# A change to a kernel

A Trainium2 kernel in raw Bass. Each change is traced through the code before it is run; then its result is given, and at the end why.

## The kernel

This version passes the check below. Parts that the changes do not touch are left out, as marked.

~~~python
import math
from contextlib import ExitStack
import concourse.bass as bass
from concourse import mybir
F32, F16, BF16 = mybir.dt.float32, mybir.dt.float16, mybir.dt.bfloat16
I32, U32 = mybir.dt.int32, mybir.dt.uint32
ACT = mybir.ActivationFunctionType
ALU = mybir.AluOpType
AX = mybir.AxisListType
P = 128
B, S, D = 4, 2048, 256
H, HD = 16, 16
E, F = 8, 512
T = B * S
C = 128
STEPS = S // C
KC = D // P
VC = HD + 1
HC = H // KC
PAIRS = H // 2
STACK = 3 * 2 * HD
FC = F // P
MT = 256
# ... lines 24 to 34 left out
C_POW, C_LN, C_PAD, C_TOKEN, C_END = 280, 284, 285, 287, 287 + STEPS * B
H_TRI, H_ONES, H_END = 0, 128, 256
B_IDENT, B_MASK, B_BLOCK, B_END = 0, P, P + C, P + C + KC * HC * VC
def constants():
# ... lines 39 to 49 left out
    f[:, C_TOKEN:] = p[:, None] + (C * np.arange(STEPS)[:, None] + S * np.arange(B)).reshape(-1)
# ... lines 51 to 55 left out
    b[:, B_MASK:B_MASK + C] = np.where(p[:, None] <= p, 0.0, -1e30)
    b[:, B_BLOCK:] = np.tile(np.repeat(p[:, None] // HD == np.arange(HC), VC, axis=1), (1, KC))
    return f, h, b
def build(nc, x, wqkvo, bqk, bv, bo, rw, w1, b1, w2, b2, cf, ch, cb, out):
    qk_dram = nc.dram_tensor("qk_parts", (2, 2, 4, P, B * C), F16, kind="Internal").ap()
    xg_dram = nc.dram_tensor("expert_in", (ROWS, ROW), F32, kind="Internal").ap()
    x_steps = x.rearrange("(b i p) d -> i p b d", b=B, p=C)
    out_steps = out[0:T].rearrange("(b i p) d -> i p b d", b=B, p=C)
    with ExitStack() as ctx:
        def sem(name):
            return ctx.enter_context(nc.semaphore(name))
        def sb(name, shape, dt, where=ctx):
            return where.enter_context(nc.sbuf_tensor(name, shape, dt))
        def ps(name):
            return ctx.enter_context(nc.psum_tensor(name, [P, 512], F32))
        w1s = sb("w1s", [P, 2, E * KC, F], F16)
        was = sb("was", [P, 2, 4, KC, D], F16)
        cfs = sb("cfs", [P, C_END], F32)
# ... lines 74 to 79 left out
        att = ExitStack()
        kst = sb("kst", [P, 2, PAIRS, B * C], F16, att)
        qst = sb("qst", [P, 2, PAIRS, 2, B * C], F16, att)
        ahl = sb("ahl", [P, 2, 2, H * C], F16, att)
        vhl = sb("vhl", [P, 2, 2, B, H * VC], F16, att)
        v = sb("v", [P, 2, B, H, VC], F32, att)
        qf = sb("qf", [P, 2, 2, B * C], F32, att)
        kf = sb("kf", [P, 2, B * C], F32, att)
        qkhl = sb("qkhl", [P, 2, 4, B * C], F16, att)
# ... lines 89 to 93 left out
        rws = sb("rws", [P, KC, E], F32, att)
# ... lines 95 to 102 left out
        mv2 = sb("mv2", [P, B, 2], F32, att)
        ve2 = sb("ve2", [P, B], F32, att)
        rs2 = sb("rs2", [P, B], F32, att)
        xn = sb("xn", [P, B, D], F32, att)
        xT = sb("xT", [P, 2, KC, B * C], F16, att)
        et = sb("et", [P, 2, B * C], F32, att)
        lt = sb("lt", [P, 2, B * C], F32, att)
        kn = sb("kn", [P, B, D], F32, att)
        state = sb("state", [P, B, KC, HC * VC], F32, att)
        ut = sb("ut", [P, KC * HC * VC], F32, att)
        rden = sb("rden", [P, 2, H], F32, att)
        at = sb("at", [P, D], F32, att)
# ... lines 115 to 121 stand in the diff
        ixf = sb("ixf", [P, B, 2], F32, att)
        pd = sb("pd", [P, 2, B], F32, att)
        oh = sb("oh", [P, B, 2, E], F32, att)
        cnt = sb("cnt", [P, B, E], F16, att)
        ctmp = sb("ctmp", [P, E], F16, att)
        carry = sb("carry", [P, E], F16, att)
        pos = sb("pos", [P, B, E], F32, att)
        sel = sb("sel", [P, B, 2, E], F32, att)
        slf = sb("slf", [P, 2 * B], F32, att)
        cur = sb("cur", [P, 2, 2 * B], I32, att)
        tiles_f = sb("tiles_f", [P, 3, E], F32, att)
        tiles_i = sb("tiles_i", [P, E], I32, att)
# ... lines 134 to 140 left out
        token_col = xn2[:].bitcast(I32)
# ... lines 142 to 146 left out
        gT = sb("gT", [P, 2, 2, KC * MT], F16, moe)
# ... lines 148 to 150 left out
        either = sb("either", [P, 2, 2], F32, moe)
        row_prob = sb("row_prob", [P, NT, 2], F32, moe)
        row_token = sb("row_token", [P, NT, 2], I32, moe)
        to_token = sb("to_token", [P, 2, 2], I32, moe)
        moe.close()
        pF = [ps("pF0"), ps("pF1")]
        pS = [ps("pS0"), ps("pS1")]
        pO = ps("pO")
        pA = ps("pA")
        pU = ps("pU")
        pR = ps("pR")
        ident = cfs[:, C_IDENT:C_IDENT + P]
# ... lines 163 to 171 stand in the diff
        wsplit_hi = sem("wsplit_hi")
        wsplit_lo = sem("wsplit_lo")
        bias_prep = sem("bias_prep")
        ones_set = sem("ones_set")
        zero_set = sem("zero_set")
        qst_zero = sem("qst_zero")
        pads_set, pads_out = sem("pads_set"), sem("pads_out")
        x_in = sem("x_in")
        ln1_st, ln1_mv, ln1_ve, ln1_rs = sem("ln1_st"), sem("ln1_mv"), sem("ln1_ve"), sem("ln1_rs")
        ln2_st, ln2_mv, ln2_ve, ln2_rs = sem("ln2_st"), sem("ln2_mv"), sem("ln2_ve"), sem("ln2_rs")
        xn_done, xr_in, xr_done = sem("xn_done"), sem("xr_in"), sem("xr_done")
# ... lines 183 to 193 left out
        xn2_done, xn2T_ps, xn2T_done, lg_ps = sem("xn2_done"), sem("xn2T_ps"), sem("xn2T_done"), sem("lg_ps")
        rt = sem("rt")
        top_gap, top_exp = sem("top_gap"), sem("top_exp")
        cnt_done, carry_done, pos_ps = sem("cnt_done"), sem("carry_done"), sem("pos_ps")
        slot_done = sem("slot_done")
        scat_out = [sem("scat_out0"), sem("scat_out1")]
        tot_ps, tail_done, tail_out, tab = sem("tot_ps"), sem("tail_done"), sem("tail_out"), sem("tab")
        TAB = 14
        RT = 11
        def front_of(j, c):
            return 2 * j + c, j + c // 2
# ... lines 205 to 211 stand in the diff
                    body(j, c)
            for c in range(LOOP1, END):
                body(0, c)
        def real(j, c):
            return not isinstance(j, int) or 0 <= c < STEPS
        xg_in = [sem("xg_in0"), sem("xg_in1")]
        w2_in = [sem(f"w2_in{n}") for n in range(E // 2)]
        b2_in, w2_hi, w2_lo = sem("b2_in"), sem("w2_hi"), sem("w2_lo")
        gt_ps, gt_hi, gt_lo, h_ps = sem("gt_ps"), sem("gt_hi"), sem("gt_lo"), sem("h_ps")
        gelu, g_hi, g_lo, y_ps = sem("gelu"), sem("g_hi"), sem("g_lo"), sem("y_ps")
        which, meta, y_biased, y_done = sem("which"), sem("meta"), sem("y_biased"), sem("y_done")
# ... lines 223 to 225 left out
        rows_T = [pR, pF[0]]
        hidden = [pS, [pO, pA]]
        y_bank = [pU, pF[1]]
        def tiles(engine, body, first=-2):
            for c in range(first, 2):
                body(0, c)
            with engine.Fori(0, (NT - 5) // 2) as j:
                for c in (2, 3):
                    body(j, c)
            for c in range(2 + (NT - 5) // 2 * 2, NT):
                body(0, c)
        def is_tile(j, c):
            return not isinstance(j, int) or 0 <= c < NT
        def feature_rows(m, par):
            return qf[:, par, m] if m < 2 else kf[:, m - 2]
        def carry_wait(engine):
            engine.sem_inc(passed[engine.engine], 1)
        block = ctx.enter_context(nc.Block())
# ... lines 244 to 250 stand in the diff
            sp.dma_start(bos[:], bo.partition_broadcast(P)).then_inc(consts_in, 16)
# ... lines 252 to 261 stand in the diff
                if ro:
                    sp.wait_ge(x1_done, 4 * r + 4)
                    sp.dma_start(out_steps[bass.ds(r, 1)].rearrange("i p b d -> p (i b) d"), x1[:]).then_inc(x1_out, 16)
                if fr:
                    par = c % 2
                    sp.dma_start(xr[:, par], x_steps[bass.ds(i, 1)].rearrange("i p b d -> p (i b) d")).then_inc(xr_in, 16)
                    sp.wait_ge(qk_hi, 4 * i + 4)
                    sp.wait_ge(qk_lo, 4 * i + 4)
                    if c >= 2:
                        sp.wait_ge(stack_in[par], 144 * (j + c // 2))
                    sp.dma_start(qk_dram[par].rearrange("h m p n -> p (h m) n"),
# ... lines 273 to 276 left out
                    else:
                        sp.wait_ge(wsplit_lo, 4)
                        sp.wait_ge(qst_zero, 2)
                    rows = qk_dram[par].rearrange("h (t k) p n -> h t (k p) n", t=2)
                    for part in range(3):
# ... lines 282 to 284 left out
                        for e in range(2):
                            r0 = 2 * HD * part + HD * e
                            sp.dma_start(qst[r0:r0 + HD, par, :, e], src[e]).then_inc(stack_in[par], 16)
                if fr and nx:
# ... lines 289 to 296 left out
                if c == STEPS:
                    for n in range(W2Q):
                        sp.wait_ge(*((sc_ps, 16 * STEPS) if n < W2Q // 2 else (o_ps, 4 * STEPS)))
                        sp.dma_start(w2raw[:, n * W2E:(n + 1) * W2E].rearrange("p e f d -> p (e f d)"),
                                     w2[:, n * W2E * FC * D:(n + 1) * W2E * FC * D]).then_inc(w2_in[n], 16)
                    sp.wait_ge(u_ps, 4 * STEPS)
                    sp.dma_start(b2s[:].rearrange("p e d -> p (e d)"), b2.partition_broadcast(P)).then_inc(b2_in, 16)
            iterations(sp, body)
# ... lines 305 to 311 left out
            for n in range(2):
                sp.wait_ge(scat_out[n], 128 * STEPS // 2)
# ... lines 314 to 316 left out
                    return
                row = sp.value_load(table[0:1, 0, bass.ds(t, 1)], min_val=0, max_val=ROWS - MT)
                if c >= 2:
                    sp.wait_ge(gt_ps, t - 1)
                    sp.wait_ge(meta, t - 1)
                sp.dma_start(xg[:, c % 2], xg_dram[bass.ds(row, MT), :].rearrange("(s p) d -> p s d", p=P)).then_inc(xg_in[c % 2], 16)
            tiles(sp, load, 0)
        @block.tensor
        def _(pe):
            def split3(out, lhs, rhs, n, first=True):
                terms = [(a, b_, k) for a, b_ in ((0, 0), (0, 1), (1, 0)) for k in range(n)]
# ... lines 328 to 339 stand in the diff
                    if k == 0:
                        pe.wait_ge(xn_done, 4 * i + 4)
                    if c >= 1:
                        pe.wait_ge(v_done, 2 * i - 1 + k)
                    for b in range(B):
                        mm = nc.tensor.transpose(pF[k][:, b * C:(b + 1) * C], xn[:, b, k * P:(k + 1) * P], ident)
                    mm.then_inc(xT_ps, 1)
                def project(m):
                    if m == 0:
                        pe.wait_ge(xT_lo, 2 * i + 2)
                        if c == 0:
# ... lines 351 to 354 left out
                    split3(pF[m % 2][:], lambda a, k: was[:, a, w, k, k0:k0 + P], lambda a, k: xT[:, a, k], KC).then_inc(qk_ps, 1)
                def values(n):
                    pe.wait_ge(qk_lin, 4 * i + 3 + n)
                    for b in (2 * n, 2 * n + 1):
                        mm = split3(pF[n][:, (b % 2) * D:(b % 2 + 1) * D], lambda a, k: xT[:, a, k, b * C:(b + 1) * C],
                                    lambda a, k: was[:, a, 2, k], KC)
                    mm.then_inc(v_ps, 1)
                def k_rows(n):
# ... lines 363 to 368 left out
                    for b in (2 * n, 2 * n + 1):
                        for k in range(KC):
                            c0 = (b % 2) * D + k * P
                            mm = nc.tensor.transpose(pU[:, c0:c0 + P], kf[:, k, b * C:(b + 1) * C], ident)
                    mm.then_inc(kn_ps, 1)
                def scores(b, n):
# ... lines 375 to 379 left out
                    o = pS[n % 2]
                    nc.tensor.matmul(o[:], ident16, mask16, start=True, stop=False, skip_group_check=True)
                    for e in range(2):
                        pr = 2 * n + e
                        mm = nc.tensor.matmul(o[:, e * 2 * C:(e + 1) * 2 * C], kst[0:STACK, sp_, pr, b * C:(b + 1) * C],
                                              qst[0:STACK, sp_, pr, :, b * C:(b + 1) * C], start=False, stop=(e == 1),
                                              skip_group_check=True)
                    mm.then_inc(sc_ps, 1)
                def attend(b):
# ... lines 389 to 395 left out
                    for k in range(KC):
                        nc.tensor.matmul(pO[:, k * HC * VC:(k + 1) * HC * VC], qf[:, sp_, k, b * C:(b + 1) * C], state[:, b, k],
# ... lines 398 to 400 left out
                    for h in range(H):
                        for a, b_ in ((0, 0), (0, 1), (1, 0)):
                            mm = nc.tensor.matmul(pO[:, h * VC:(h + 1) * VC], ahl[:, b % 2, a, h * C:(h + 1) * C],
                                                  vhl[:, sp_, b_, b, h * VC:(h + 1) * VC], start=False,
                                                  stop=(h == H - 1 and a == 1), skip_group_check=True)
                    mm.then_inc(o_ps, 1)
# ... lines 407 to 409 left out
                    for k in range(KC):
                        mm = nc.tensor.matmul(pU[:, k * HC * VC:(k + 1) * HC * VC], kn[:, b, k * P:(k + 1) * P],
                                              v[:, sp_, b, k * HC:(k + 1) * HC].rearrange("p h c -> p (h c)"), start=True, stop=True)
                    mm.then_inc(u_ps, 1)
                def out_transpose(s, b):
                    g = 4 * s + b
                    pe.wait_ge(at_done, g + 1)
                    for k in range(KC):
                        mm = nc.tensor.transpose(pA[:, k * C:(k + 1) * C], at[:, k * P:(k + 1) * P], ident)
                    mm.then_inc(aT_ps, 1)
                def out_project(s, b):
                    g = 4 * s + b
                    pe.wait_ge(aT_lo, g + 1)
                    if not (first_s and b == 0):
                        pe.wait_ge(x1_done, g)
# ... lines 425 to 442 stand in the diff
                    pe.wait_ge(cnt_done, q + 1)
                    if c != 3:
                        pe.wait_ge(carry_done, q)
                    else:
                        pe.wait_ge(zero_set, 2)
                    o = pR[:, POS:POS + B * E]
                    nc.tensor.matmul(o, chs[:, H_TRI:H_TRI + P], cnt[:].rearrange("p b e -> p (b e)"), start=True, stop=False,
                                     skip_group_check=True)
                    for d in range(1, B):
                        nc.tensor.matmul(o[:, d * E:], chs[:, H_ONES:H_ONES + P],
                                         cnt[:, 0:B - d].rearrange("p b e -> p (b e)"), start=False, stop=False,
                                         skip_group_check=True)
                    nc.tensor.matmul(o, chs[:, H_ONES:H_ONES + P], carry[:].unsqueeze(1).to_broadcast([P, B, E]), start=False,
                                     stop=True, skip_group_check=True).then_inc(pos_ps, 1)
                if fr:
                    x_transposes(0)
# ... lines 459 to 464 stand in the diff
                if bk:
# ... lines 466 to 471 stand in the diff
                    scores(0, 2)
                if ro:
                    out_project(r, 3)
                if fr:
# ... lines 476 to 482 stand in the diff
                if bk:
                    attend(0)
                    scores(1, 1)
                if fr:
                    project(3)
                if bk:
                    out_transpose(s, 0)
                    scores(1, 2)
                if ro:
                    route_transpose(0)
                if bk:
                    scores(1, 3)
                    out_project(s, 0)
                if ro:
                    route_logits(0)
                    route_transpose(1)
# ... lines 499 to 502 left out
                if ro:
                    route_logits(1)
                    route_transpose(2)
                if fr:
                    values(0)
# ... lines 508 to 510 left out
                if ro:
                    route_logits(2)
                    route_transpose(3)
                if bk:
                    scores(2, 3)
                    out_project(s, 1)
                    scores(3, 0)
                    attend(2)
                    scores(3, 1)
                if ro:
                    route_logits(3)
                if bk:
                    out_transpose(s, 2)
                    scores(3, 2)
                    out_project(s, 2)
                    scores(3, 3)
                if fr:
# ... lines 528 to 533 stand in the diff
            pe.wait_ge(slot_done, STEPS)
            nc.tensor.matmul(pR[:, 0:E], chs[:, H_ONES:H_ONES + P], carry[:], start=True, stop=True).then_inc(tot_ps, 1)
            def tile(j, c):
                t, th = front_of(j, c)
                def hidden_layer():
                    p1 = (c + 1) % 2
                    e = pe.value_load(table[0:1, 1, bass.ds(t + 1, 1)], min_val=0, max_val=E - 1)
                    pe.wait_ge(gt_lo, t + 2)
                    if c == -1:
                        pe.wait_ge(w1_lo, E * KC)
                    if c + 1 >= 2:
                        pe.wait_ge(gelu, 4 * t)
                    for f in range(FC):
                        mm = split3(hidden[p1][f // 2][:, (f % 2) * MT:(f % 2 + 1) * MT],
                                    lambda a, k: w1s[:, a, bass.ds(e * KC + k, 1), f * P:(f + 1) * P].rearrange("p e f -> p (e f)"),
                                    lambda a, k: gT[:, p1, a, k * MT:(k + 1) * MT], KC)
                        if f % 2:
                            mm.then_inc(h_ps, 1)
                def turn():
# ... lines 553 to 555 left out
                    for k in range(KC):
                        for s in range(MT // P):
                            mm = nc.tensor.transpose(rows_T[c % 2][:, k * MT + s * P:k * MT + (s + 1) * P],
                                                     xg[:, c % 2, s, k * P:(k + 1) * P], ident)
                    mm.then_inc(gt_ps, 1)
                def second_layer():
# ... lines 562 to 567 left out
                    for s in range(MT // P):
                        mm = split3(y_bank[c % 2][:, s * D:(s + 1) * D], lambda a, f: ghl[:, c % 2, a, f, s * P:(s + 1) * P],
                                    lambda a, f: w2s[:, a, bass.ds(e, 1), f].rearrange("p e d -> p (e d)"), FC)
                    mm.then_inc(y_ps, 1)
# ... lines 572 to 574 left out
                    turn()
                if is_tile(j, c):
                    second_layer()
            pe.wait_ge(tab, TAB)
            tiles(pe, tile)
        @block.scalar
        def _(act):
            raw = kst[:].bitcast(F32).rearrange("p a b c -> p (a b c)")[:, 0:4 * KC * D]
            act.dma_start(raw.rearrange("p (w n) -> p w n", w=4 * KC),
                          wqkvo.rearrange("w (k p) n -> p (w k) n", p=P)).then_inc(raw_in, 16)
            act.dma_start(cbs[:], cb).then_inc(consts_in, 16)
            act.wait_ge(raw_in, 16)
# ... lines 587 to 599 stand in the diff
                    if c >= 2:
                        act.wait_ge(u_ps, 4 * s)
                    nc.scalar.activation(kn[:, 2 * n:2 * n + 2].rearrange("p b d -> p (b d)"), pU[:], ACT.Copy).then_inc(kn_done, 1)
                def score_hi(b, n):
                    g = 16 * s + 4 * b + n
                    act.wait_ge(sc_ps, g + 1)
                    if n == 0 and not (c == 1 and b < 2):
                        act.wait_ge(o_ps, 4 * s + b - 1)
                    nc.scalar.activation(ahl[:, b % 2, 0, n * 4 * C:(n + 1) * 4 * C], pS[n % 2][:], ACT.Relu).then_inc(sc_hi, 1)
                def x_hi(k):
                    act.wait_ge(xT_ps, 2 * i + k + 1)
                    if c >= 1:
                        act.wait_ge(v_ps, 2 * i)
                    nc.scalar.activation(xT[:, 0, k], pF[k][:], ACT.Copy).then_inc(xT_hi, 1)
                def feature_in(m):
# ... lines 615 to 618 left out
                    nc.scalar.activation(e_, pF[m % 2][:], ACT.Relu, bias=negb[:, m:m + 1], scale=-1.0 / WS).then_inc(qk_neg, 1)
                    nc.scalar.activation(l_, pF[m % 2][:], ACT.Relu, bias=linb[:, m:m + 1], scale=QS / WS).then_inc(qk_lin, 1)
                def feature_exp(m):
                    e_ = et[:, m % 2]
                    act.wait_ge(qk_neg, 8 * i + 2 * m + 1)
                    nc.scalar.activation(e_, e_, ACT.Exp, bias=cfs[:, C_LN:C_LN + 1], scale=-1.0).then_inc(qk_neg, 1)
                def feature(m):
                    feature_in(m)
                    feature_exp(m)
                def qk_high(m):
                    act.wait_ge(qk_f, 4 * i + m + 1)
                    if c >= 1:
                        act.wait_ge(qk_out, 16 * i)
                    nc.scalar.activation(qkhl[:, 0, m], feature_rows(m, par), ACT.Copy).then_inc(qk_hi, 1)
                def v_high():
                    act.wait_ge(v_done, 2 * i + 2)
                    if c >= 2:
                        act.wait_ge(o_ps, 4 * (i - 1))
                    nc.scalar.activation(vhl[:, par, 0].rearrange("p b n -> p (b n)"),
                                         v[:, par].rearrange("p b h c -> p (b h c)"), ACT.Copy).then_inc(v_hi, 1)
# ... lines 639 to 647 stand in the diff
                    nc.scalar.activation(aT[:, 0].rearrange("p k n -> p (k n)"), pA[:, 0:KC * C], ACT.Copy).then_inc(aT_hi, 1)
                def w1_high():
                    act.wait_ge(w1_in, 16 * i + 16)
                    nc.scalar.activation(w1s[:, 0, bass.ds(i, 1)].rearrange("p i f -> p (i f)"), w1raw[:], ACT.Copy,
                                         scale=WS).then_inc(w1_hi, 1)
                if fr:
                    x_hi(0)
# ... lines 655 to 671 stand in the diff
                if bk:
                    score_hi(0, 2)
                if fr:
# ... lines 675 to 680 stand in the diff
                if bk:
                    score_hi(1, 0)
                if fr:
                    feature(2)
                    qk_high(1)
                if bk:
                    score_hi(1, 1)
                if bk:
                    out_hi(s, 0)
                if fr:
# ... lines 691 to 700 stand in the diff
                    qk_high(2)
                if ro:
                    row_copy(1)
                if bk:
                    score_hi(2, 0)
                if fr:
                    qk_high(3)
                if bk:
                    score_hi(2, 1)
                if ro:
                    row_copy(2)
# ... lines 712 to 714 left out
                if ro:
                    row_copy(3)
# ... lines 717 to 724 left out
                if fr:
                    v_high()
            def w2_high(n):
                act.wait_ge(w2_in[n], 16)
                nc.scalar.activation(w2s[:, 0, n * W2E:(n + 1) * W2E].rearrange("p e f d -> p (e f d)"),
                                     w2raw[:, n * W2E:(n + 1) * W2E].rearrange("p e f d -> p (e f d)"), ACT.Copy,
                                     scale=WS).then_inc(w2_hi, 1)
            iterations(act, body)
            for n in range(2, W2Q):
                w2_high(n)
            def tile(j, c):
# ... lines 736 to 745 left out
                if is_tile(j, c + 2):
# ... lines 747 to 749 left out
                    nc.scalar.activation(gT[:, c % 2, 0], rows_T[c % 2][:], ACT.Copy).then_inc(gt_hi, 1)
                if is_tile(j, c + 1):
# ... lines 752 to 754 left out
                    nc.scalar.activation(ghl[:, p1, 0].rearrange("p f n -> p (f n)"), g[:, p1].rearrange("p f n -> p (f n)"),
                                         ACT.Copy).then_inc(g_hi, 1)
# ... lines 757 to 759 left out
        def _(dve):
# ... lines 761 to 773 left out
                dve.wait_ge(x1_done, 4 * s + b + 1)
                V.bn_stats(st2[:, b], x1[:, b]).then_inc(ln2_st, 1)
            def norm1_stats(i, c):
                dve.wait_ge(x_in, 16 * i + 16)
                for b in range(B):
                    V.bn_stats(st1[:, b], xs[:, b]).then_inc(ln1_st, 1)
                norm_moments(i, st1, mv1, ve1, (ln1_st, ln1_mv, ln1_ve))
            def norm1_apply(i, c, half):
                if half == 0:
                    dve.wait_ge(ln1_rs, i + 1)
                    if c >= 1:
# ... lines 785 to 796 stand in the diff
                    cols = slice(n * 4 * C, (n + 1) * 4 * C)
                    V.scalar_tensor_tensor(ahl[:, b % 2, 1, cols], pS[n % 2][:], 0.0, ahl[:, b % 2, 0, cols], ALU.max,
                                           ALU.subtract).then_inc(sc_lo, 1)
                def x_lo(k):
                    dve.wait_ge(xT_hi, 2 * i + k + 1)
                    V.tensor_tensor(xT[:, 1, k], pF[k][:], xT[:, 0, k], ALU.subtract).then_inc(xT_lo, 1)
                def norm2_apply():
                    dve.wait_ge(ln2_rs, r + 1)
                    if c >= 4:
                        dve.wait_ge(scat_out[rp], 128 * rh)
                    for b in range(B):
                        V.tensor_scalar(xn2[:, rp, b, 0:D], x1[:, b], mv2[:, b, 0:1], rs2[:, b:b + 1], ALU.subtract,
                                        ALU.mult).then_inc(xn2_done, 1)
# ... lines 810 to 821 left out
                def state_part(b):
# ... lines 823 to 826 left out
                    V.tensor_tensor(ut[:], pU[:, 0:KC * HC * VC], block_mask, ALU.mult).then_inc(ut_done, 1)
                def out_lo(s, b):
                    g = 4 * s + b
                    dve.wait_ge(aT_hi, g + 1)
                    V.tensor_tensor(aT[:, 1].rearrange("p k n -> p (k n)"), pA[:, 0:KC * C], aT[:, 0].rearrange("p k n -> p (k n)"),
                                    ALU.subtract).then_inc(aT_lo, 1)
                def residual(s, b, buffer):
                    g = 4 * s + b
                    dve.wait_ge(wo_ps, g + 1)
                    if b == 0:
                        dve.wait_ge(xr_done, s + 1)
                        if c >= 2:
                            dve.wait_ge(x1_out, 16 * s)
                            dve.wait_ge(xn2_done, 4 * s)
                    V.scalar_tensor_tensor(x1[:, b], pA[:, D:2 * D], 1.0 / WS, xr[:, buffer, b], ALU.mult, ALU.add).then_inc(x1_done, 1)
                    stats2(s, b)
                def values(n):
                    dve.wait_ge(v_ps, 2 * i + 1 + n)
                    if c >= 2 and n == 0:
                        dve.wait_ge(u_ps, 4 * (i - 1))
                    V.scalar_tensor_tensor(v[:, par, 2 * n:2 * n + 2, :, 0:HD],
                                           pF[n][:].rearrange("p (b h c) -> p b h c", b=2, h=H), 1.0 / WS,
                                           bvs[:].rearrange("p (h c) -> p h c", h=H).unsqueeze(1).to_broadcast([P, 2, H, HD]),
                                           ALU.mult, ALU.add).then_inc(v_done, 1)
# ... lines 851 to 855 left out
                def router():
                    links[0] = 0
                    dve.wait_ge(lg_ps, 4 * r + 4)
                    link(r, V.tensor_copy(lg[:].rearrange("p b e -> p (b e)"), pR[:, LOGITS:LOGITS + B * E]))
# ... lines 860 to 869 left out
                    link(r, V.tensor_tensor(oh[:].rearrange("p b t e -> p (b t) e"),
                                            cfs[:, C_IOTA8:C_IOTA8 + E].unsqueeze(1).to_broadcast([P, 2 * B, E]),
                                            ixf[:].rearrange("p b t -> p (b t)").unsqueeze(2).to_broadcast([P, 2 * B, E]), ALU.is_equal))
                    V.tensor_tensor(cnt[:], oh[:, :, 0], oh[:, :, 1], ALU.add).then_inc(cnt_done, 1)
                def row_data():
                    links[0] = 5
                    V.tensor_copy(token_col[:, qp, :, TOKEN], cfs[:, bass.ds(q * B + C_TOKEN, B)])
                    V.tensor_copy(xn2[:, qp, :, FIRST], ixf[:, :, 0])
# ... lines 878 to 880 left out
                    V.tensor_copy(xn2[:, qp, :, PROB1], pd[:, 0])
                    V.tensor_tensor(xn2[:, qp, :, PROB2], pd[:, 0], pd[:, 1], ALU.mult)
                def router_slots():
                    dve.wait_ge(pos_ps, q + 1)
                    caps = cfs[:, C_CAPS:C_CAPS + E].unsqueeze(1).to_broadcast([P, B, E])
                    link(q, V.tensor_tensor(pos[:], pR[:, POS:POS + B * E].rearrange("p (b e) -> p b e", b=B), caps, ALU.add))
# ... lines 887 to 890 left out
                    V.tensor_copy(cur[:, qp], slf[:]).then_inc(slot_done, 1)
# ... lines 892 to 899 left out
                if fr:
# ... lines 901 to 904 left out
                if ro:
# ... lines 906 to 908 left out
                if sc:
# ... lines 910 to 913 left out
                if ro:
# ... lines 915 to 922 left out
                if ro:
                    norm2_apply()
                if c == STEPS + 1:
# ... lines 926 to 930 left out
                if fr:
# ... lines 932 to 936 left out
                if nx:
# ... lines 938 to 943 left out
                if fr:
                    values(0)
# ... lines 946 to 949 left out
                    residual(s, 1, sp_)
                    score_lo(3, 0)
                if nx:
                    norm1_apply(i + 1, c + 1, 0)
                if bk:
                    attention(2)
                    state_part(2)
                    score_lo(3, 1)
                    out_lo(s, 2)
                    score_lo(3, 2)
                    residual(s, 2, sp_)
# ... lines 961 to 970 stand in the diff
                if c == 0:
# ... lines 972 to 977 stand in the diff
            raw = kst[:].bitcast(F32).rearrange("p a b c -> p (a b c)")[:, 0:4 * KC * D].rearrange("p (w k n) -> p w k n", w=4, k=KC)
            for half in range(2):
                norm1_apply(0, 0, half)
            for w in range(4):
                dve.wait_ge(wsplit_hi, w + 1)
                V.scalar_tensor_tensor(was[:, 1, w], raw[:, w], WS, was[:, 0, w], ALU.mult, ALU.subtract).then_inc(wsplit_lo, 1)
            V.memset(pads[:].rearrange("p s d -> p (s d)"), 0.0)
            def w2_low(n):
                dve.wait_ge(w2_hi, n + 1)
                lot = lambda x: x.rearrange("p e f d -> p (e f d)")
                V.scalar_tensor_tensor(lot(w2s[:, 1, n * W2E:(n + 1) * W2E]), lot(w2raw[:, n * W2E:(n + 1) * W2E]), WS,
                                       lot(w2s[:, 0, n * W2E:(n + 1) * W2E]), ALU.mult, ALU.subtract).then_inc(w2_lo, 1)
            iterations(dve, body)
# ... lines 991 to 996 left out
            caps = cfs[:, C_CAPS:C_CAPS + E]
            chain(V.tensor_copy(tiles_f[:, 0], pR[:, 0:E]))
# ... lines 999 to 1003 left out
            chain(V.tensor_tensor(upto, mine.unsqueeze(1).to_broadcast([P, E, E]),
                                  cfs[:, C_TRI8:C_TRI8 + E * E].rearrange("p (a b) -> p a b", a=E), ALU.mult))
            chain(V.tensor_reduce(tiles_f[:, 2], upto, AX.X, ALU.add))
            number = cfs[:, C_TILES:C_TILES + NT]
# ... lines 1008 to 1045 left out
                    dve.wait_ge(y_ps, t + 1)
                    if c == 0:
                        dve.wait_ge(b2_in, 16)
                    if c >= 2:
                        dve.wait_ge(added, 32 * (t - 1))
                    V.scalar_tensor_tensor(yt[:, c % 2], y_bank[c % 2][:].rearrange("p (s d) -> p s d", s=2), 1.0 / WS,
                                           b2s[:, bass.ds(e, 1)].to_broadcast([P, 2, D]), ALU.mult, ALU.add).then_inc(y_biased, 1)
                    dve.wait_ge(y_biased, t + 1)
                    for s in range(MT // P):
                        weight = row_prob[:, bass.ds(t, 1), s:s + 1].rearrange("p t s -> p (t s)")
                        V.tensor_scalar(yt[:, c % 2, s], yt[:, c % 2, s], weight, None, ALU.mult).then_inc(y_done, 1)
            tiles(dve, tile)
# ... lines 1058 to 1078 stand in the diff
                    pool.wait_ge(qk_lin, 4 * i + m + 1)
                    if c >= 2 and m == 0:
                        pool.wait_ge(o_ps, 4 * (i - 1))
                    if c >= 1 and m == 2:
                        pool.wait_ge(kn_ps, 2 * i)
                    G.tensor_tensor(feature_rows(m, par), et[:, m % 2], lt[:, m % 2], ALU.add).then_inc(qk_f, 1)
                def low(m):
                    pool.wait_ge(qk_hi, 4 * i + m + 1)
                    G.tensor_tensor(qkhl[:, 1, m], feature_rows(m, par), qkhl[:, 0, m], ALU.subtract).then_inc(qk_lo, 1)
                def state_add(b):
                    g = 4 * s + b
                    pool.wait_ge(ut_done, g + 1)
                    pool.wait_ge(o_ps, g + 1)
                    sb_ = state[:, b].rearrange("p k n -> p (k n)")
                    G.tensor_tensor(sb_, sb_, ut[:], ALU.add).then_inc(state_new, 1)
                def scatter(b):
                    if b == 0:
                        pool.wait_ge(slot_done, q + 1)
                        carry_wait(pool)
                    for t in range(2):
                        G.indirect_dma_start(xg_dram, bass.IndirectOffsetOnAxis(ap=cur[:, qp, 2 * b + t:2 * b + t + 1], axis=0),
                                             xn2[:, qp, b], None).then_inc(scat_out[qp], 16)
                def v_low():
                    pool.wait_ge(v_hi, i + 1)
                    G.tensor_tensor(vhl[:, par, 1].rearrange("p b n -> p (b n)"), v[:, par].rearrange("p b h c -> p (b h c)"),
                                    vhl[:, par, 0].rearrange("p b n -> p (b n)"), ALU.subtract).then_inc(v_lo, 1)
                if fr:
                    feature(0)
                if ro:
                    rstd(r, ve2, rs2, ln2_ve, ln2_rs)
                if fr:
# ... lines 1110 to 1115 left out
                if fr:
# ... lines 1117 to 1119 left out
                if nx:
                    rstd(i + 1, ve1, rs1, ln1_ve, ln1_rs)
                if sc:
# ... lines 1123 to 1125 left out
                if sc:
                    scatter(1)
                if fr:
                    add_bo(i, c)
                if sc:
                    scatter(2)
                if bk:
                    state_add(2)
                if sc:
                    scatter(3)
                if fr:
                    v_low()
# ... lines 1138 to 1143 stand in the diff
                if not is_tile(j, c):
                    return
                if c == 0:
                    pool.wait_ge(x1_out, 16 * STEPS)
                    pool.wait_ge(pads_out, 16 * (E + 1))
                else:
                    pool.wait_ge(added, 32 * t)
                pool.wait_ge(meta, t + 1)
                G.tensor_copy(to_token[:, c % 2], row_token[:, bass.ds(t, 1)].rearrange("p t s -> p (t s)")).then_inc(token_copy, 1)
                pool.wait_ge(token_copy, t + 1)
                pool.wait_ge(y_done, 2 * t + 2)
                carry_wait(pool)
                for s in range(MT // P):
                    G.indirect_dma_start(out, bass.IndirectOffsetOnAxis(ap=to_token[:, c % 2, s:s + 1], axis=0), yt[:, c % 2, s],
# ... lines 1158 to 1161 left out
def kernel(**inputs):
# ... lines 1163 to 1167 left out
    data = {
# ... lines 1169 to 1174 left out
        "w1": a["w1"].reshape(E, F, KC, P).transpose(3, 0, 2, 1).reshape(P, E * KC * F),
# ... lines 1176 to 1178 left out
        "cf": f,
# ... lines 1180 to 1191 left out
~~~

## The check

Each version is built for the chip and then run in the instruction-level simulator with its race detector on. The run must end, and the outputs must be finite and agree with the reference within bounds. A version can fail by a data race, a semaphore race, a deadlock, NaN or inf, wrong values, a read of memory that it has not written, or a refusal by the build. The simulator fills memory that was never written with NaN and refuses most reads of bytes that still belong to an earlier tile.

## Change 1, to the kernel above

~~~diff
--- before.py
+++ after.py
@@ -115,7 +115,7 @@
         aT = sb("aT", [P, 2, KC, C], F16, att)
         x1 = sb("x1", [P, B, D], F32, att)
         xn2 = sb("xn2", [P, 2, B, ROW], F32, att)
-        xn2T = sb("xn2T", [P, KC, C], F32, att)
+        xn2T = sb("xn2T", [P, 2, KC, C], F32, att)
         lg = sb("lg", [P, B, E], F32, att)
         mx = sb("mx", [P, B, 8], F32, att)
         ix = sb("ix", [P, B, 8], U32, att)
@@ -163,9 +163,11 @@
         block_mask = cbs[:, B_BLOCK:B_END]
         ident16 = cbs[:, B_IDENT:B_IDENT + P]
         mask16 = cbs[:, B_MASK:B_MASK + C].unsqueeze(1).to_broadcast([P, 4, C])
+        route_bank = lambda c, b: [pR, pS[0], pS[1], pF[0]][b] if c == STEPS + 1 else pR
         LOGITS, POS = KC * C, KC * C + B * E
         consts_in = sem("consts_in")
-        CONSTS = 16 * 8
+        cf_in = sem("cf_in")
+        CONSTS = 16 * 7
         passed = {nc.vector.engine: sem("passed_dve"), nc.gpsimd.engine: sem("passed_pool")}
         raw_in = sem("raw_in")
         w1_in, w1_hi, w1_lo = sem("w1_in"), sem("w1_hi"), sem("w1_lo")
@@ -205,7 +207,10 @@
         LOOP0, LOOP1 = 5, 15
         END = STEPS + 3
         def iterations(engine, body):
-            for c in range(LOOP0):
+            body(0, 0)
+            body(0, 1, back=False)
+            body(0, 1, front=False)
+            for c in range(2, LOOP0):
                 body(0, c)
             with engine.Fori(0, (LOOP1 - LOOP0) // 2) as j:
                 for c in (LOOP0, LOOP0 + 1):
@@ -244,7 +249,7 @@
         @block.sync
         def _(sp):
             sp.dma_start(xs[:], x_steps[0]).then_inc(x_in, 16)
-            sp.dma_start(cfs[:], cf).then_inc(consts_in, 16)
+            sp.dma_start(cfs[:], cf).then_inc(cf_in, 16)
             sp.dma_start(bqks[:], bqk).then_inc(consts_in, 16)
             sp.dma_start(chs[:], ch).then_inc(consts_in, 16)
             sp.dma_start(bvs[:], bv.partition_broadcast(P)).then_inc(consts_in, 16)
@@ -252,10 +257,10 @@
             sp.dma_start(rws[:], rw.rearrange("(k p) e -> p k e", p=P)).then_inc(consts_in, 16)
             sp.dma_start(b1s[:], b1).then_inc(consts_in, 16)
             sp.dma_start(w1raw[:], w1[:, 0:F]).then_inc(w1_in, 16)
-            def body(j, c):
+            def body(j, c, front=True, back=True):
                 i, _ = front_of(j, c)
                 r, _ = front_of(j, c - 2)
-                fr, ro, nx = real(j, c), real(j, c - 2), real(j, c + 1)
+                fr, ro, nx = front and real(j, c), real(j, c - 2), front and real(j, c + 1)
                 if nx:
                     sp.wait_ge(xn_done, 4 * i + 4)
                     sp.dma_start(xs[:], x_steps[bass.ds(i + 1, 1)].rearrange("i p b d -> p (i b) d")).then_inc(x_in, 16)
@@ -328,12 +333,13 @@
                 for t, (a, b_, k) in enumerate(terms):
                     mm = nc.tensor.matmul(out, lhs(a, k), rhs(b_, k), start=(t == 0), stop=(t == len(terms) - 1))
                 return mm
-            def body(j, c):
+            def body(j, c, front=True, back=True):
                 i, _ = front_of(j, c)
                 s, _ = front_of(j, c - 1)
                 r, _ = front_of(j, c - 2)
                 q, _ = front_of(j, c - 3)
-                fr, bk, ro, sc = real(j, c), real(j, c - 1), real(j, c - 2), real(j, c - 3)
+                fr, bk, ro, sc = front and real(j, c), back and real(j, c - 1), real(j, c - 2), real(j, c - 3)
+                turn_k = front and real(j, c - 1)
                 par, sp_ = c % 2, (c - 1) % 2
                 first_s, first_r = c == 1, c == 2
                 def x_transposes(k):
@@ -425,18 +431,17 @@
                     split3(pA[:, D:2 * D], lambda a, k: aT[:, a, k], lambda a, k: was[:, a, 3, k], KC).then_inc(wo_ps, 1)
                 def route_transpose(b):
                     g = 4 * r + b
-                    if b == 0:
-                        pe.wait_ge(xn2_done, 4 * r + 4)
-                        if not first_r:
-                            pe.wait_ge(slot_done, r)
+                    pe.wait_ge(xn2_done, g + 1)
+                    if b == 0 and not first_r:
+                        pe.wait_ge(slot_done, r)
                     for k in range(KC):
-                        mm = nc.tensor.transpose(pR[:, k * C:(k + 1) * C], xn2[:, c % 2, b, k * P:(k + 1) * P], ident)
+                        mm = nc.tensor.transpose(route_bank(c, b)[:, k * C:(k + 1) * C], xn2[:, c % 2, b, k * P:(k + 1) * P], ident)
                     mm.then_inc(xn2T_ps, 1)
                 def route_logits(b):
                     g = 4 * r + b
                     pe.wait_ge(xn2T_done, g + 1)
                     for k in range(KC):
-                        mm = nc.tensor.matmul(pR[:, LOGITS + b * E:LOGITS + (b + 1) * E], xn2T[:, k], rws[:, k],
+                        mm = nc.tensor.matmul(pR[:, LOGITS + b * E:LOGITS + (b + 1) * E], xn2T[:, b % 2, k], rws[:, k],
                                               start=(k == 0), stop=(k == KC - 1))
                     mm.then_inc(lg_ps, 1)
                 def route_positions():
@@ -459,6 +464,7 @@
                     x_transposes(1)
                 if bk:
                     scores(0, 0)
+                if turn_k:
                     k_rows(0)
                 if ro:
                     out_transpose(r, 3)
@@ -466,6 +472,13 @@
                     scores(0, 1)
                 if sc:
                     route_positions()
+                if c == STEPS + 1:
+                    out_project(r, 3)
+                    for b in range(B):
+                        route_transpose(b)
+                    for b in range(B):
+                        route_logits(b)
+                    return
                 if fr:
                     project(0)
                 if bk:
@@ -476,7 +489,9 @@
                     project(1)
                 if bk:
                     scores(0, 3)
+                if turn_k:
                     k_rows(1)
+                if bk:
                     scores(1, 0)
                 if fr:
                     project(2)
@@ -528,6 +543,7 @@
                     values(1)
                 if bk:
                     attend(3)
+            pe.wait_ge(cf_in, 16)
             pe.wait_ge(consts_in, CONSTS)
             iterations(pe, body)
             pe.wait_ge(carry_done, STEPS)
@@ -587,13 +603,15 @@
             for w in range(4):
                 nc.scalar.activation(was[:, 0, w], raw.rearrange("p (w k n) -> p w k n", w=4, k=KC)[:, w], ACT.Copy,
                                      scale=WS).then_inc(wsplit_hi, 1)
+            act.wait_ge(cf_in, 16)
             act.wait_ge(consts_in, CONSTS)
-            def body(j, c):
+            def body(j, c, front=True, back=True):
                 i, _ = front_of(j, c)
                 s, _ = front_of(j, c - 1)
                 r, _ = front_of(j, c - 2)
                 q, _ = front_of(j, c - 3)
-                fr, bk, ro, sc = real(j, c), real(j, c - 1), real(j, c - 2), real(j, c - 3)
+                fr, bk, ro, sc = front and real(j, c), back and real(j, c - 1), real(j, c - 2), real(j, c - 3)
+                turn_k = front and real(j, c - 1)
                 par = c % 2
                 def kn_rows(n):
                     act.wait_ge(kn_ps, 2 * s + 1 + n)
@@ -639,9 +657,10 @@
                 def row_copy(b):
                     g = 4 * r + b
                     act.wait_ge(xn2T_ps, g + 1)
-                    if not (c == 2 and b == 0):
-                        act.wait_ge(lg_ps, g)
-                    nc.scalar.activation(xn2T[:].rearrange("p k n -> p (k n)"), pR[:, 0:KC * C], ACT.Copy).then_inc(xn2T_done, 1)
+                    if not (c == 2 and b < 2):
+                        act.wait_ge(lg_ps, g - 1)
+                    nc.scalar.activation(xn2T[:, b % 2].rearrange("p k n -> p (k n)"), route_bank(c, b)[:, 0:KC * C],
+                                         ACT.Copy).then_inc(xn2T_done, 1)
                 def out_hi(s, b):
                     g = 4 * s + b
                     act.wait_ge(aT_ps, g + 1)
@@ -655,17 +674,18 @@
                     x_hi(1)
                 if bk:
                     score_hi(0, 0)
+                if turn_k:
                     kn_rows(0)
                 if ro:
                     out_hi(r, 3)
-                if c == STEPS + 1:
-                    w2_high(0)
-                    w2_high(1)
                 if bk:
                     score_hi(0, 1)
                 if sc:
                     act.wait_ge(top_gap, q + 1)
                     nc.scalar.activation(pd[:, 1], pd[:, 0], ACT.Exp).then_inc(top_exp, 1)
+                if c == STEPS + 1:
+                    w2_high(0)
+                    w2_high(1)
                 if fr:
                     w1_high()
                     feature(0)
@@ -675,6 +695,7 @@
                     feature(1)
                 if bk:
                     score_hi(0, 3)
+                if turn_k:
                     kn_rows(1)
                 if fr:
                     qk_high(0)
@@ -691,10 +712,10 @@
                     feature_in(3)
                 if bk:
                     score_hi(1, 2)
+                if ro:
+                    row_copy(0)
                 if fr:
                     feature_exp(3)
-                if ro:
-                    row_copy(0)
                 if bk:
                     score_hi(1, 3)
                 if fr:
@@ -785,12 +806,13 @@
                         dve.wait_ge(xT_ps, 2 * i)
                 for b in (2 * half, 2 * half + 1):
                     V.tensor_scalar(xn[:, b], xs[:, b], mv1[:, b, 0:1], rs1[:, b:b + 1], ALU.subtract, ALU.mult).then_inc(xn_done, 1)
-            def body(j, c):
+            def body(j, c, front=True, back=True):
                 i, _ = front_of(j, c)
                 s, _ = front_of(j, c - 1)
                 r, rh = front_of(j, c - 2)
                 q, qh = front_of(j, c - 3)
-                fr, bk, ro, nx, sc = real(j, c), real(j, c - 1), real(j, c - 2), real(j, c + 1), real(j, c - 3)
+                fr, bk, ro, sc = front and real(j, c), back and real(j, c - 1), real(j, c - 2), real(j, c - 3)
+                nx = front and real(j, c + 1)
                 par, sp_, rp, qp = c % 2, (c - 1) % 2, c % 2, (c - 3) % 2
                 def score_lo(b, n):
                     dve.wait_ge(sc_hi, 16 * s + 4 * b + n + 1)
@@ -961,10 +983,10 @@
                     score_lo(3, 3)
                 if nx:
                     norm1_apply(i + 1, c + 1, 1)
+                if fr:
+                    values(1)
                 if ro:
                     router()
-                if fr:
-                    values(1)
                 if bk:
                     attention(3)
                     state_part(3)
@@ -972,6 +994,7 @@
                     for n in range(2):
                         V.tensor_copy(pads[:].bitcast(I32)[:, n, TOKEN:TOKEN + 1], cfs[:, C_PAD + n:C_PAD + n + 1]).then_inc(pads_set, 1)
             norm1_stats(0, 0)
+            dve.wait_ge(cf_in, 16)
             dve.wait_ge(consts_in, CONSTS)
             V.tensor_scalar(negb[:], bqks[:], -1.0, None, ALU.mult).then_inc(bias_prep, 1)
             V.tensor_scalar(linb[:], bqks[:], QS, None, ALU.mult).then_inc(bias_prep, 1)
@@ -1058,21 +1081,20 @@
         @block.gpsimd
         def _(pool):
             G = nc.gpsimd
-            for hf in range(2):
-                G.memset(qst[:, hf].bitcast(F32).rearrange("p a b c -> p (a b c)"), 0.0).then_inc(qst_zero, 1)
-            pool.wait_ge(consts_in, CONSTS)
+            pool.wait_ge(cf_in, 16)
             def rstd(i, ve, rs, made, done):
                 pool.wait_ge(made, i + 1)
                 G.tensor_tensor(rs[:], ve[:], cfs[:, C_POW:C_POW + B], ALU.pow).then_inc(done, 1)
             def add_bo(i, c):
                 pool.wait_ge(xr_in, 16 * i + 16)
                 G.tensor_tensor(xr[:, c % 2], xr[:, c % 2], bos[:].unsqueeze(1).to_broadcast([P, B, D]), ALU.add).then_inc(xr_done, 1)
-            def body(j, c):
+            def body(j, c, front=True, back=True):
                 i, _ = front_of(j, c)
                 s, _ = front_of(j, c - 1)
                 r, _ = front_of(j, c - 2)
                 q, qh = front_of(j, c - 3)
-                fr, bk, ro, nx, sc = real(j, c), real(j, c - 1), real(j, c - 2), real(j, c + 1), real(j, c - 3)
+                fr, bk, ro, sc = front and real(j, c), back and real(j, c - 1), real(j, c - 2), real(j, c - 3)
+                nx = front and real(j, c + 1)
                 par, sp_, qp = c % 2, (c - 1) % 2, (c - 3) % 2
                 def feature(m):
                     pool.wait_ge(qk_neg, 8 * i + 2 * m + 2)
@@ -1138,6 +1160,9 @@
                 if bk:
                     state_add(3)
             rstd(0, ve1, rs1, ln1_ve, ln1_rs)
+            for hf in range(2):
+                G.memset(qst[:, hf].bitcast(F32).rearrange("p a b c -> p (a b c)"), 0.0).then_inc(qst_zero, 1)
+            pool.wait_ge(consts_in, CONSTS)
             iterations(pool, body)
             def tile(j, c):
                 t, _ = front_of(j, c)
~~~

### Trace

1. Hunks in order.
 - `xn2T` gains a 2-slot dimension.
 - `route_bank` names pR, pS[0], pS[1], pF[0] for c == STEPS+1, and pR otherwise.
 - `cf_in` is new and CONSTS goes from 8 to 7 units.
 - `iterations` splits c=1 into a front call, then a back call.
 - The sync queue sends cfs on `cf_in`. Every body gains front/back, with `turn_k` on PE and ACT.
 - `route_transpose` waits per batch; `route_logits` reads slot b%2.
 - PE gets a special path for c=17 that ends in `return`. PE, ACT, DVE and Pool wait on cf_in.
 - ACT: row_copy is slotted, w2_high comes later, and row_copy(0) precedes feature_exp(3).
 - DVE: values(1) precedes router. Pool: rstd(0) precedes the qst memsets and the consts wait.

2. Constants. The DMAs left on consts_in are bqks, chs, bvs, bos, rws and b1s on the sync queue (the visible loads and bv, with b1s) and cbs on ACT. That is seven, so 112 can be reached only when all have landed. cf_in has one DMA of 16. Pool's rstd(0) reads ve1 (`wait_ge(made, 1)`) and `cfs[:, C_POW...]`, both covered. The other constants come after its consts wait. PE, ACT and DVE wait on both semaphores.

3. qst memset moved later. Does any DMA reach qst first? Sync's first staging waits `qst_zero, 2` and `wsplit_lo, 4`. Pool's rstd(0) waits only on DVE's norm1_stats(0), which needs only x_in as printed; norm_moments' body is left out but unchanged. No cycle.

4. Split at c=1, PE. Front call: i=1, s=0, fr true, bk false, turn_k true, ro and sc false. x_transposes(k) waits xn_done 8 and v_done 1+k, both from i=0. k_rows(0) follows, project(0), project(1), k_rows(1), project(2), project(3), then values. Back call: turn_k false, so k_rows is not repeated and kn_ps stays at 2 for s=0.
 Does front work wait on back work? Pool's `if c >= 1 and m == 2: wait_ge(kn_ps, 2)` does need both k_rows. They sit in the front call before project(2), so it is met. This is why turn_k exists.

5. Split at c=1, ACT. kn_rows(0) and kn_rows(1) run in the front call. x_hi waits v_ps 2 and qk_high waits qk_out 16, both from i=0. v_high's o_ps wait applies only for c>=2. DVE values likewise skips u_ps at c=1, and it writes v[:,1] while s=0 lives in v[:,0]. No front wait among the printed ones names sc_ps, o_ps, u_ps or x1_done of step 0. The waits inside k_rows are left out.

6. Buffers kept alive between the halves. Back 1 reads qf[:,0], v[:,0], vhl[:,0], kst/qst slot 0 and kn. Front 1 writes parity 1 and kn for s=0. kf is overwritten by i=1, but attend does not read kf, and k_rows has already read it. pU holds k_rows, then the attend product; kn_rows has emptied it before kn is used by attend. Front 2 comes after back 1 on every queue, with the old c>=2 waits (o_ps 4, u_ps 4) unchanged.

7. Sync at c=1 with front=False has fr, nx and ro false, so no duplicate loads. DVE and Pool take nx from front, so stats, rstd and norm1_apply for i=2 run once. norm1_apply(2) waits xT_ps 4, given by front 1's transposes. add_bo(1) waits xr_in 32 and touches xr[:,1]; residual of s=0 uses slot 0. At c=16, turn_k is true with real(15), so k_rows still runs for s=15; at c=17 it is false.

8. xn2T slots. For g=4r+b, row_copy overwrites what logits g-2 read; it needs lg_ps >= g-1. First trips: g=0,1 skip; g=2 waits 1; c=3,b=0,g=4 waits 3; c=17,b=0,g=60 waits 59. Parity of b equals parity of g. Exact.

9. pR in an ordinary trip. The order is transpose(0), logits(0) (waits xn2T_done g+1), transpose(1). ACT's read of pR therefore finishes before PE writes pR again. For b=0, `slot_done, r` covers DVE's reads of positions and logits. The per-batch wait xn2_done g+1 covers exactly the batch being read, since DVE increments after each tensor_scalar.

10. c=17 on PE: out_transpose(15,3), route_positions(14), out_project(15,3), four transposes, four logits. Transpose 0 waits xn2_done 61 and slot_done 15. Residual 3 needs wo_ps 64, issued before the transposes, and slot_done 15 follows positions(14). Logits(0) waits xn2T_done 61, and row_copy(0) was the only ACT read of pR. Row copies 1 to 3 read pS[0], pS[1], pF[0] while logits write pR, so the banks are disjoint. The PSUM page makes same-bank access of two engines an error; here none meet.

11. Are those banks free? pS was last read by score_hi/score_lo of s=15. xn2_done for r=15 needs residual(15,3), hence attend(3) and its ahl low part, which DVE made from pS earlier in its FIFO queue. pF[0] was last read by DVE values(0) of i=15, also long before xn2_done 61. Later tile work: PE waits `slot_done, STEPS`, which needs router(15), which needs lg_ps 64 and thus all row copies.
 The `return` drops nothing: all remaining calls are fr, bk or turn_k calls, all false here, or the ro calls just issued.

12. ACT at c=17: exp waits top_gap 15, made by router(14) at c=16. w2_high then waits w2_in, issued at c=16. DVE's w2_low waits w2_hi, which depends on nothing later. row_copy(2) waits lg_ps 61, reachable after row copies 0 and 1 and logits(0).

13. row_copy(0) before feature_exp(3): does xn2_done need qk_neg of m=3? norm2_apply needs ln2_rs, from Pool's rstd after feature(0) only, and scat_out of the previous trip's parity. PE has scores(1,2) before the transpose, and ACT serves that before row_copy. No cycle.
 values(1) before router: PE issues route_logits(3) and values(1) with no wait on router(r), and feature_exp(3) is no longer behind it.

14. Space. att's big tensors through qkhl are 103424 B. The visible rest (xn, xT, et, lt, kn 20480; state, ut 5440; at, aT, x1 6144; xn2 about 8400; xn2T 2048; small ones about 2000), with xs, xr, w1raw and biases about 16400, gives near 164300. w1s, was and constants give about 44600, and pads about 2100. That is near 211000 of about 212,800 usable. Several declarations are left out, so this is an estimate with a thin margin. The moe overlays cover early att tensors, ahead of xn2T; their exact extent is left out.

15. Weighing. No fault was found. The riskiest new access is PE's transposes into pS and pF[0] at c=17, closed by `pe.wait_ge(xn2_done, g + 1)` through the residual chain. What remains uncertain is SBUF room and the hidden waits in k_rows. The forecast is a pass.

Verdict before the run: it passes the check (chance of passing: 85 in 100).

### Result

The version passed the check.

## Why change 1 passed

A near version deadlocked:

~~~text
DeadlockException: Deadlock detected!
simulate(): machine quiescent with 41 timeline(s) still parked — deadlock:
  core 0 I-6059: parked on SemWait { wait: SyncWait { sync_type: semaphore, id: 134, ant_name: Some("qk_f"), wait_mode: sem_ge_imm, wait_value: Some(7), wait_reg: None }, receive_overhead_ns: 4 }
  core 0 I-731: parked on SemWait { wait: SyncWait { sync_type: semaphore, id: 148, ant_name: Some("sc_lo"), wait_mode: sem_ge_imm, wait_value: Some(1), wait_reg: None }, receive_overhead_ns: 29 }
  core 0 I-752
~~~

From that version to this one:

~~~diff
--- before.py
+++ after.py
@@ -340,4 +340,5 @@
                 q, _ = front_of(j, c - 3)
                 fr, bk, ro, sc = front and real(j, c), back and real(j, c - 1), real(j, c - 2), real(j, c - 3)
+                turn_k = front and real(j, c - 1)
                 par, sp_ = c % 2, (c - 1) % 2
                 first_s, first_r = c == 1, c == 2
@@ -464,4 +465,5 @@
                 if bk:
                     scores(0, 0)
+                if turn_k:
                     k_rows(0)
                 if ro:
@@ -488,5 +490,7 @@
                 if bk:
                     scores(0, 3)
+                if turn_k:
                     k_rows(1)
+                if bk:
                     scores(1, 0)
                 if fr:
@@ -608,4 +612,5 @@
                 q, _ = front_of(j, c - 3)
                 fr, bk, ro, sc = front and real(j, c), back and real(j, c - 1), real(j, c - 2), real(j, c - 3)
+                turn_k = front and real(j, c - 1)
                 par = c % 2
                 def kn_rows(n):
@@ -670,4 +675,5 @@
                 if bk:
                     score_hi(0, 0)
+                if turn_k:
                     kn_rows(0)
                 if ro:
@@ -690,4 +696,5 @@
                 if bk:
                     score_hi(0, 3)
+                if turn_k:
                     kn_rows(1)
                 if fr:
~~~

The place most easily broken is the split of c=1 into `body(0, 1, back=False)` and `body(0, 1, front=False)`. In the front half i=1, and Pool's `feature(2)` has `if c >= 1 and m == 2: pool.wait_ge(kn_ps, 2 * i)`, so it needs both `k_rows` of s=0. Under `turn_k = front and real(j, c - 1)` PE issues `k_rows(0)` and `k_rows(1)` in that half before `project(2)`, and ACT issues both `kn_rows` there.

The near version kept them under `bk`, so they fell into the back half. Pool then stops at kn_ps 2 and qk_f stays at 6. ACT's `qk_high(2)` waits for `4 * i + m + 1` = 7, which is the message's `qk_f` 7. ACT therefore never reaches back `score_hi(0, 0)`, DVE's `score_lo` lacks sc_hi, and sc_lo never reaches 1. The message's `sc_lo` 1 is likely PE at `scores(0, 2)`, whose wait is left out. `k_rows(1)` stands behind it on PE, so the cycle closes. The rule comes from the code: each queue issues in order, and a wait must not depend on an instruction queued behind its own dependants.

On a chip. No chip run of this version is shown, and a pass in the simulator leaves that open.

The trace in hindsight. The forecast was right. Step 4 decided it: it named Pool's kn_ps 2 wait, placed both `k_rows` before `project(2)`, and gave that as the reason for `turn_k`. The near run confirms it.

Step 13 is false in "feature_exp(3) is no longer behind it": `feature_exp(3)` on ACT was not behind DVE's `router` before. After the change it stands behind `row_copy(0)`, where it formerly stood ahead.

The recounted waits hold: lg_ps 1, 3, 59 and 61, xn2_done 61, slot_done 15 and seven constant loads.

Steps 4, 5 and 6 rested partly on the left-out waits of `k_rows`, step 11 on left-out calls after `return`, and step 14 on left-out sizes. The pass settles the space doubt and those waits for the checker.

To carry over. When an iteration is split into a front and a back call on in-order queues, list each front wait, such as Pool's on `kn_ps`, and check that every increment it needs is issued in the front half or earlier on all the engines that produce or drain it.
